# A change to a kernel

A Trainium2 kernel in Tile for eight cores. Each change is traced through the code before it is run; then its result is given, and at the end why.

## The inputs

From the reference program:

~~~python
kernel_name = 'mk_decoder_postln_d1_seqx_r4_12008f'
~~~

The reference program's inputs, by name, type and shape, before any split over the cores:

~~~text
x: bfloat16 [16, 256, 256]
ctx_1024: bfloat16 [16, 256, 256]
L0_attn_W_in: bfloat16 [1024, 256]
L0_attn_b_in: bfloat16 [1024]
L0_attn_conv_w: bfloat16 [512, 1, 4]
L0_attn_conv_b: bfloat16 [512]
L0_attn_W_ssm: bfloat16 [32, 512]
L0_attn_b_ssm: bfloat16 [32]
L0_attn_A: bfloat16 [32, 32]
L0_attn_Bv: bfloat16 [32]
L0_attn_Cv: bfloat16 [32]
L0_attn_Dv: bfloat16 [512]
L0_attn_W_out: bfloat16 [256, 512]
L0_attn_b_out: bfloat16 [256]
L0_xattn_Wq: bfloat16 [256, 256]
L0_xattn_bq: bfloat16 [256]
L0_xattn_Wk: bfloat16 [256, 256]
L0_xattn_bk: bfloat16 [256]
L0_xattn_Wv: bfloat16 [256, 256]
L0_xattn_bv: bfloat16 [256]
L0_xattn_Wo: bfloat16 [256, 256]
L0_xattn_bo: bfloat16 [256]
L0_ffn_Wr: bfloat16 [256, 8]
L0_ffn_W1: bfloat16 [8, 256, 1024]
L0_ffn_W2: bfloat16 [8, 1024, 256]
~~~

## The kernel

This version passes the check below. Lines that stand in the diff are not repeated here, as marked.

~~~python
from concourse import mybir
import concourse.bass as bass
from concourse.replica_groups import get_cc_xor_peer_info
F32 = mybir.dt.float32
BF = mybir.dt.bfloat16
I32 = mybir.dt.int32
I16 = mybir.dt.int16
AF = mybir.ActivationFunctionType
OP = mybir.AluOpType
ET = mybir.EngineType
AX = mybir.AxisListType
EPS = 1e-5
CAP = 640.0
def input_shard_spec():
    rows = (("core_a", "core_b", "hbm"), None, None)
    return {"x": rows, "ctx_1024": rows}
def kernel(tc, ins, outs):
    with tc.sbuf_pool(name="sb", bufs=1) as pool:
        with tc.manual_schedule(engines={ET.PE, ET.Activation, ET.DVE, ET.Pool}):
            _body(tc, ins, outs[0], pool)
def _body(tc, ins, out, pool):
    nc = tc.nc
    V, S, T, G, SY = nc.vector, nc.scalar, nc.tensor, nc.gpsimd, nc.sync
    m = "L0_attn_"
    a = "L0_xattn_"
    f = "L0_ffn_"
    def sb(shape, dt, name, **k):
        return pool.tile(shape, dt, name=name, **k)
    xf = ins["x"][:, :, :].flatten_outer_dims()
    cf = ins["ctx_1024"][:, :, :].flatten_outer_dims()
    ones = sb([128, 128], BF, "ones")
    V.memset(ones[:], 1.0)
    xT = sb([128, 2, 512], BF, "xT")
    SY.dma_start_transpose(out=xT[:], in_=xf)
    winT = sb([128, 2, 1024], BF, "winT")
    SY.dma_start_transpose(out=winT[:, :, 0:512], in_=ins[m + "W_in"][0:512, :])
    SY.dma_start_transpose(out=winT[:, :, 512:1024], in_=ins[m + "W_in"][512:1024, :])
    wssmT = sb([128, 4, 32], BF, "wssmT")
    SY.dma_start_transpose(out=wssmT[:], in_=ins[m + "W_ssm"][:, :])
    woutT = sb([128, 4, 512], BF, "woutT")
    SY.dma_start_transpose(out=woutT[:, :, 0:256], in_=ins[m + "W_out"][:, :])
    cwb = sb([128, 16], BF, "cwb")
    pra = sb([12, 128], BF, "pra")
    prb = sb([10, 128], BF, "prb")
    Aw = sb([32, 32], BF, "Aw")
    BC = sb([32, 2], BF, "BC")
    bsr = sb([1, 32], BF, "bsr")
    ident = sb([128, 128], BF, "ident")
# ... lines 49 to 58 stand in the diff
        G.dma_start(out=bsr[:], in_=ins[m + "b_ssm"][:].unsqueeze(0))
        G.dma_start(out=prb[0:4, :], in_=ins[m + "Dv"][:].rearrange("(c p) -> c p", p=128))
        G.dma_start(out=prb[4:6, :], in_=ins[a + "bq"][:].rearrange("(c p) -> c p", p=128))
        G.dma_start(out=prb[6:8, :], in_=ins[a + "bk"][:].rearrange("(c p) -> c p", p=128))
        G.dma_start(out=prb[8:10, :], in_=ins[a + "bv"][:].rearrange("(c p) -> c p", p=128))
    ctxT = sb([128, 2, 512], BF, "ctxT")
    SY.dma_start_transpose(out=ctxT[:], in_=cf)
    wT = {}
# ... lines 67 to 79 stand in the diff
    w2 = sb([128, 8, 8, 256], BF, "w2")
    for e in range(8):
        SY.dma_start(out=w1[:, e, :, :], in_=ins[f + "W1"][e, :, :].rearrange("(k p) f -> p k f", p=128))
        SY.dma_start(out=w2[:, e, :, :], in_=ins[f + "W2"][e, :, :].rearrange("(k p) d -> p k d", p=128))
    S.preload_act_table(AF.Silu)
    xhp = sb([128, 4, 2, 260], BF, "xhp")
    V.memset(xhp[:, :, :, 0:3], 0.0)
    vpad = sb([32, 388], BF, "vpad")
# ... lines 88 to 94 stand in the diff
    dg = sb([128, 16, 128], BF, "dg", tag="dg")
# ... lines 96 to 136 stand in the diff
                T.transpose(ps[:, k * 256 + i * 128:k * 256 + i * 128 + 128], x1[:, 2 * b + i, k * 128:k * 128 + 128], ident[:])
    def q_mm(b, gi, ps):
        for k in range(2):
            T.matmul(ps, wT["Wq"][:, k, gi * 128:gi * 128 + 128], x1T[:, k, b * 256:b * 256 + 256], start=(k == 0), stop=(k == 1))
    with tc.psum_pool(name="psf", bufs=1) as pf:
        def bank(name, dt=F32):
            return pf.tile([128, 512 if dt == F32 else 1024], dt, name=name, tag="p", bufs=8)
        def chain(i):
            n = 1 << i
            ps = bank("pw_ps")
            cur, nxt = pq[i % 2], pq[(i + 1) % 2]
            if n < 128:
                T.matmul(ps[0:32, 0:32], cur[:, 1, :], cur[:, 0, :], start=True, stop=True)
                T.matmul(ps[0:32, 32:64], cur[:, 0, :], cur[:, 1, :], start=True, stop=True)
            T.matmul(ps[0:32, 64:64 + n], cur[:, 1, :], vv[:, 0:n], start=True, stop=True)
            if n < 128:
                V.tensor_copy(nxt[:].rearrange("p a b -> p (a b)"), ps[0:32, 0:64])
            V.tensor_copy(vv[:, n:2 * n], ps[0:32, 64:64 + n])
        def diag(eng, c):
            for i in range(4 * c, 4 * c + 4):
                eng.tensor_scalar(dg[:, i, :], ident[:], cwf[:, i:i + 1], None, op0=OP.mult)
        def xh_mm(c):
            ps = bank("xh_ps")
            for k in range(2):
                T.matmul(ps[:], winT[:, k, c * 128:c * 128 + 128], xT[:, k, :], start=(k == 0), stop=(k == 1))
            dst = xhp[:, c, :, 3:259]
            if c % 2:
                S.activation(dst, ps[:].rearrange("p (b t) -> p b t", b=2), AF.Identity, bias=pr[:, c:c + 1])
            else:
                V.tensor_scalar(dst, ps[:].rearrange("p (b t) -> p b t", b=2), pr[:, c:c + 1], None, op0=OP.add)
        def gate(c):
            ps = bank("gt_ps")
            for k in range(2):
                T.matmul(ps[:], winT[:, k, 512 + c * 128:640 + c * 128], xT[:, k, :], start=(k == 0), stop=(k == 1))
            S.activation(sg[:, c, :], ps[:], AF.Silu, bias=pr[:, 4 + c:5 + c])
        def conv(c):
            ps = bank("cv_ps")
            for k in range(4):
                T.matmul(ps[:], dg[:, c * 4 + k, :], xhp[:, c, :, k:k + 256], start=(k == 0), stop=(k == 3))
# ... lines 176 to 236 stand in the diff
            if eng is S:
                S.activation(kT[:, gi, eo, :], kps[gi][:], AF.Identity, scale=emask[:, eo:eo + 1],
# ... lines 239 to 315 stand in the diff
        sct, pet, avt, mvs, wop, lgp = {}, {}, {}, {}, {}, {}
        def scores(i):
            b, gi, eo, ra = units[i]
            sct[i] = sc = pa.tile([128, 2, 512], F32, name="sc", tag="sc", bufs=2)
            for kt in range(2):
                for r2 in range(2):
                    q = slice(32 * (2 * ra + r2), 32 * (2 * ra + r2) + 32)
                    ks = slice(b * 256 + kt * 128, b * 256 + kt * 128 + 128)
                    T.matmul(sc[:, r2, kt * 256:kt * 256 + 256], kT[q, gi, eo, ks], qT[q, gi, b * 256:b * 256 + 256], start=True, stop=True)
        def expo(i):
            pet[i] = sb([128, 2, 512], BF, "pexp", bufs=3)
            S.activation(pet[i][:], sct[i][:], AF.Exp)
        def av_alloc(b):
            avt[b] = [pa.tile([128, 512], F32, name=f"av{qt}", tag=f"av{qt}", bufs=1) for qt in range(2)]
        def avmm(i):
            b, gi, eo, ra = units[i]
            if i % 8 == 0:
                av_alloc(b)
            for r2 in range(2):
                h = gi * 8 + 2 * (2 * ra + r2) + eo
                for qt in range(2):
                    for kt in range(2):
                        T.matmul(avt[b][qt][:, h * 17:h * 17 + 17], pet[i][:, r2, kt * 256 + qt * 128:kt * 256 + qt * 128 + 128],
                                 vaug[:, b * 2 + kt, h, :], start=(kt == 0), stop=(kt == 1))
        def warm(b, n):
            for _ in range(n):
                T.matmul(avt[b][1][:, 272:512], ones[:], dg[:, 0:2, 0:120], start=True, stop=True)
        def post_norm(b, k, qts=(0, 1)):
            for qt in qts:
                avv = avt[b][qt][:, k * 136:k * 136 + 136].rearrange("p (h d) -> p h d", d=17)
                rz = sb([128, 8], F32, "rz", bufs=2)
                V.reciprocal(rz[:], avv[:, :, 16])
                V.tensor_tensor(osb[:, 2 * b + qt, k * 128:k * 128 + 128].rearrange("p (h d) -> p h d", d=16), avv[:, :, 0:16],
                                rz[:].unsqueeze(2).broadcast_to([128, 8, 16]), op=OP.mult)
        def post_ot(b, k, eng):
            ps = mm_ps("ot_ps", BF)
            for i in range(2):
                T.transpose(ps[:, i * 128:i * 128 + 128], osb[:, 2 * b + i, k * 128:k * 128 + 128], ident[:])
            dst = oT[:, 2 * b:2 * b + 2, k, :]
            src = ps[:, 0:256].rearrange("p (j t) -> p j t", j=2)
            if eng is V:
                V.tensor_copy(dst, src)
            else:
                S.activation(dst, src, AF.Copy)
        def post_wo(b):
            mvs[b] = mv = mv_tile("mv2")
            wop[b] = []
# ... lines 363 to 373 stand in the diff
        def post_x2t(b, eng):
            for i in range(2):
                ps = mm_ps("x2t_ps", BF)
                for k in range(2):
                    T.transpose(ps[:, k * 128:k * 128 + 128], x2[:, 2 * b + i, k * 128:k * 128 + 128], ident[:])
                dst = x2T[:, :, (2 * b + i) * 128:(2 * b + i) * 128 + 128]
                src = ps[:, 0:256].rearrange("p (k t) -> p k t", k=2)
                if eng is V or (eng is None and i == 0):
# ... lines 382 to 398 stand in the diff
            V.tensor_copy(x1T[:, :, 256:512], ps[:, 0:512].rearrange("p (k t) -> p k t", k=2))
        def f_q():
            for gi in range(2):
# ... lines 402 to 411 stand in the diff
            expo(i)
            if i + 2 < 16:
                scores(i + 2)
            avmm(i)
# ... lines 416 to 446 stand in the diff
    with tc.psum_pool(name="psm", bufs=1) as pm_:
        def f1_ps(name, dt=F32):
            return pm_.tile([128, 2, 512] if dt == F32 else [128, 2048], dt, name=name, tag="f1", bufs=3)
        def f2_ps(name, i, dt=F32):
            return pm_.tile([128, 512] if dt == F32 else [128, 1024], dt, name=name, tag=f"f2{i}", bufs=1)
        w8b = w8[:].unsqueeze(1).broadcast_to([128, 4, 8])
        wps = f1_ps("wps")
# ... lines 454 to 463 stand in the diff
        V.tensor_reduce(m8[:], e8[:], AX.X, OP.max)
        oh = sb([128, 4, 8], BF, "oh")
        V.tensor_tensor(oh[:], e8[:], bc8(m8[:]), op=OP.is_equal)
        ltm = sb([128, 4, 8], BF, "ltm")
        V.tensor_tensor(ltm[:], w8b, bc8(m8[:]), op=OP.is_lt)
# ... lines 469 to 475 stand in the diff
        for j in range(4):
            T.matmul(rc[:, 8:16], ones[:], ltm[:, j, :], start=(j == 0), stop=(j == 3))
        T.matmul(rk[:, 0:32], tri[:], oh[:].rearrange("p j e -> p (j e)"), start=True, stop=False)
        for q in range(1, 4):
            T.matmul(rk[:, 8 * q:32], ones[:], oh[:, 0:4 - q, :].rearrange("p j e -> p (j e)"), start=False, stop=False)
        for j in range(4):
            T.matmul(rk[:, 0:32], ones[:], ltm[:, j, :].unsqueeze(1).broadcast_to([128, 4, 8]), start=False, stop=(j == 3))
        ci = sb([1, 16], I32, "ci")
        cnt = sb([128, 8], F32, "cnt")
        V.tensor_scalar(ci[:, 0:8], rc[0:1, 0:8], 1.0, None, op0=OP.max)
        V.tensor_copy(ci[:, 8:16], rc[0:1, 8:16])
        S.activation(cnt[:], rc[:, 0:8], AF.Copy)
        rko = sb([128, 4, 8], F32, "rko")
        V.tensor_tensor(rko[:], rk[:, 0:32].rearrange("p (j e) -> p j e", e=8), oh[:], op=OP.mult)
        off = sb([128, 8], F32, "off")
        pos = sb([128, 4], F32, "pos")
        V.tensor_reduce(pos[:], rko[:], AX.X, OP.add)
        V.tensor_copy(off[:], rc[:, 8:16])
        P = sb([128, 4, 512], BF, "P", tag="sg")
        for j in range(4):
            V.tensor_scalar(P[:, j, :], iot[:], pos[:, j:j + 1], None, op0=OP.is_equal)
        warm2(8)
        allc = sb([128, 8, 8], F32, "allc")
        with tc.collective(replica_groups=[list(range(8))], shared_outs=[allc[:]], sems=1) as cc:
            (recv,) = cc.sems
            cc.remote_dma_broadcast_einops(allc[:], cnt[:], remote_sem=recv, repeat="R p f -> S p R f")
            cc.wait_inc(recv, 16, acquire=[allc[:]])
        why = "expert counts of 512 tokens, clamped to at least 1, and their prefix sums"
        regs = {}
        for eng, et in ((S, ET.Activation), (T, ET.PE), (G, ET.Pool), (V, ET.DVE)):
            src = ci[0:1, 8:16] if eng is G else ci[0:1, 0:16] if eng is V else ci[0:1, 0:8]
            _, regs[et] = nc.values_load_multi_w_load_instructions(
                src, engines=(et,), min_val=0, max_val=512, skip_runtime_bounds_check_because=why)
        nPE, nACT, nDVE = [list(regs[e])[0:8] for e in (ET.PE, ET.Activation, ET.DVE)]
        ofs = list(regs[ET.DVE])[8:16]
        ofp = list(regs[ET.Pool])
        sT = [T.shape_register(e) for e in range(8)]
        sS = [S.shape_register(e) for e in range(8)]
        sV = [V.shape_register(e) for e in range(8)]
        for h in range(2):
            es = range(4 * h, 4 * h + 4)
            T.move_shape([sT[e] for e in es], [[(1, nPE[e])] for e in es])
            S.move_shape([sS[e] for e in es], [[(1, nACT[e]), (512, 2)] for e in es])
            V.move_shape([sV[e] for e in es], [[(1, nDVE[e]), (512, 2)] for e in es])
        sS1 = [S.shape_register(8 + e) for e in range(8)]
        for h in range(2):
            es = range(4 * h, 4 * h + 4)
            S.move_shape([sS1[e] for e in es], [[(1, nACT[e])] for e in es])
        for k in range(2):
            ps = f2_ps("xs_ps", k)
            for j in range(4):
                T.matmul(ps[:], x2[:, j, k * 128:k * 128 + 128], P[:, j, :], start=(j == 0), stop=(j == 3))
            if k:
                V.tensor_copy(xsT[:, k, 0:512], ps[:])
# ... lines 530 to 541 stand in the diff
            return xsT[:, k, 0:512] if e == 0 else xe[e % 4][:, k, :]
        def load_x(e, eng, o):
            eng.tensor_copy(xe[e % 4][:], xsT[:, :, bass.ds(o[e], 512)])
        def ffn1(e, q):
            ps = f1_ps("f1")
            for i in range(2):
                ft = 2 * q + i
                for k in range(2):
# ... lines 550 to 556 stand in the diff
        def ffn2(e, dm):
            ps = f2_ps("f2", dm)
            for ft in range(8):
                T.matmul(ps[:].shape_from_register(sT[e]), w2[:, e, ft, dm * 128:dm * 128 + 128],
                         he[e % 2][:, ft, :].shape_from_register(sT[e]), start=(ft == 0), stop=(ft == 7))
            dst = yT[:, dm, 0:512] if e == 0 else ye[e % 2][:, dm, :]
            S.activation(dst.shape_from_register(sS1[e]), ps[:].shape_from_register(sS1[e]), AF.Copy)
            if dm == 1 and e > 0:
# ... lines 565 to 579 stand in the diff
            V.tensor_reduce(ge[:], gm[:].rearrange("p r e -> p e r"), AX.X, OP.add)
            V.tensor_tensor(ge[:], ge[:], off[:], op=OP.subtract)
            gt = sb([128, 4, 8], F32, "gt")
            V.tensor_tensor(gt[:], oh[:], ge[:].unsqueeze(1).broadcast_to([128, 4, 8]), op=OP.mult)
            gr = sb([128, 4], F32, "gr")
            V.tensor_reduce(gr[:], gt[:], AX.X, OP.add)
            V.tensor_tensor(gr[:], gr[:], pos[:], op=OP.add)
            kept = sb([128, 4], F32, "kept")
            V.tensor_scalar(kept[:], gr[:], CAP, None, op0=OP.is_lt)
            V.tensor_scalar(cx[:], kept[:], -1.0, 2.0, op0=OP.mult, op1=OP.add)
            V.tensor_tensor(cy[:], kept[:], pm[:], op=OP.mult)
            for j in range(4):
                G.tensor_scalar(xa[:, j, :], x2[:, j, :], cx[:, j:j + 1], None, op0=OP.mult)
        load_x(1, V, ofs)
        for q in range(4):
            ffn1(0, q)
        load_x(2, V, ofs)
        load_x(3, G, ofp)
        for e in range(8):
            n = e + 1
            if n < 8:
                ffn1(n, 0)
                ffn1(n, 1)
                ffn1(n, 2)
            ffn2(e, 0)
            if n < 8:
                ffn1(n, 3)
            ffn2(e, 1)
# ... lines 608 to 614 stand in the diff
        for st in range(4):
            for k in range(2):
                T.transpose(yp[st // 2][:, (st % 2) * 256 + k * 128:(st % 2) * 256 + k * 128 + 128], yT[:, k, st * 128:st * 128 + 128], ident[:])
        V.tensor_copy(ys[:, 0:2, :].rearrange("p s d -> p (s d)"), yp[0][:, 0:512])
        S.activation(ys[:, 2:4, :].rearrange("p s d -> p (s d)"), yp[1][:, 0:512], AF.Copy)
# ... lines 620 to 628 stand in the diff
                for arm in tc.SwitchCoreId([ET.Pool], n=128):
                    r = arm.logical % 8
                    if r == 0:
                        if j == 0:
                            cc.wait_entry_barrier(synchronizes=[every[0][:]])
                        tot = sum(bin(get_cc_xor_peer_info(arm.logical + q, q, node_id_4=arm.node_id_4).peer_dma_mask).count("1") for q in range(1, 8))
                        cc.wait_inc(cc.sems[j], tot, acquire=[every[j][:]])
                    else:
                        p = get_cc_xor_peer_info(arm.logical, r, node_id_4=arm.node_id_4)
                        cc.remote_dma(every[j][:, r, :], fin[:, j, :], remote_sem=cc.sems[j], pid=p.peer_pid,
                                      routing_id=p.peer_routing_id, dma_engine_mask=p.peer_dma_mask)
                SY.dma_start(out=of[:, 0, j, :], in_=fin[:, j, :])
                SY.dma_start(out=of[:, 1:8, j, :], in_=every[j][:, 1:8, :])
            mv3 = {}
            for jp in range(2):
                mv3[jp] = mv_tile("mv3")
                for i in range(2):
                    j = 2 * jp + i
                    ps = ups[j]
                    for st in range(4):
# ... lines 649 to 655 stand in the diff
                    ln_apply(fin[:, j, :], pre3[:, j, :], mv3[jp], i)
                    send(j)
~~~

## The check

Each version is built for the chip and then run in the instruction-level simulator with its race detector on. The run must end, and the outputs must be finite and agree with the reference within bounds. A version can fail by a data race, a semaphore race, a deadlock, NaN or inf, wrong values, a read of memory that it has not written, or a refusal by the build. The simulator fills memory that was never written with NaN and refuses most reads of bytes that still belong to an earlier tile. Tile gives a tile its slot at its first write; tiles of one tag take their slots in the order in which the code first writes them, while other ready work may be reordered; a deadlock over slots is found when the kernel is built. The race detector takes semaphore waits and drains, with what follows from them, as order. Queue order serves between TensorE's matmuls and transposes, except in the row-tile case below; on another engine it does not order a compute instruction's write after an earlier compute instruction's read, whatever the distance. It also counts as data races, when nothing orders them, two engines on one PSUM bank and 32-partition quadrant, reads included; two matmuls from different row tiles of one tiling mode into one bank and quadrant; and two Pool instructions in which different Q7 cores both read or both write the same 16 partitions, the cores being counted from each operand's start partition. A wait on an engine's compute instruction covers its earlier compute instructions. Most reads of SBUF or PSUM bytes last written under another tensor's name are refused, padding included.

## Change 1, to the kernel above

~~~diff
--- before.py
+++ after.py
@@ -49,10 +49,10 @@
     G.affine_select(out=ident[:], in_=ones[:], pattern=[[1, 128]], compare_op=OP.is_equal, fill=0.0,
                     base=0, channel_multiplier=-1)
     with nc.allow_non_contiguous_dma(reason="small parameters"):
+        S.dma_start(out=Aw[:], in_=ins[m + "A"][:, :])
+        G.dma_start(out=BC[:, 0:1], in_=ins[m + "Cv"][:].unsqueeze(1))
         S.dma_start(out=cwb[:].rearrange("p (c k) -> p c k", k=4),
                     in_=ins[m + "conv_w"][:, 0, :].rearrange("(c p) k -> p c k", p=128))
-        G.dma_start(out=Aw[:], in_=ins[m + "A"][:, :])
-        G.dma_start(out=BC[:, 0:1], in_=ins[m + "Cv"][:].unsqueeze(1))
         S.dma_start(out=pra[0:8, :], in_=ins[m + "b_in"][:].rearrange("(c p) -> c p", p=128))
         S.dma_start(out=pra[8:12, :], in_=ins[m + "conv_b"][:].rearrange("(c p) -> c p", p=128))
         G.dma_start(out=BC[:, 1:2], in_=ins[m + "Bv"][:].unsqueeze(1))
@@ -67,13 +67,13 @@
     for n in ("Wk", "Wv", "Wq", "Wo"):
         wT[n] = sb([128, 2, 256], BF, n + "T")
     SY.dma_start_transpose(out=wT["Wk"][:], in_=ins[a + "Wk"][:, :])
-    rows = sb([128, 2, 256], BF, "rows")
+    rows = sb([1, 2, 256], BF, "rows")
     xn = sb([128, 4, 256], BF, "xn")
     SY.dma_start(out=xn[:], in_=xf.rearrange("(j p) d -> p j d", p=128))
-    SY.dma_start(out=rows[:, 0, :], in_=ins[m + "b_out"][:].unsqueeze(0).broadcast_to([128, 256]))
+    SY.dma_start(out=rows[:, 0, :], in_=ins[m + "b_out"][:].unsqueeze(0))
     for n in ("Wv", "Wq", "Wo"):
         SY.dma_start_transpose(out=wT[n][:], in_=ins[a + n][:, :])
-    SY.dma_start(out=rows[:, 1, :], in_=ins[a + "bo"][:].unsqueeze(0).broadcast_to([128, 256]))
+    SY.dma_start(out=rows[:, 1, :], in_=ins[a + "bo"][:].unsqueeze(0))
     wr = sb([128, 2, 8], BF, "wr")
     SY.dma_start(out=wr[:], in_=ins[f + "Wr"][:, :].rearrange("(k p) e -> p k e", p=128))
     w1 = sb([128, 8, 2, 1024], BF, "w1")
@@ -88,7 +88,6 @@
     V.memset(vpad[:, 0:131], 0.0)
     emask = sb([128, 2], F32, "emask")
     par = sb([128, 1], I32, "par")
-    nhalf = sb([128, 2], F32, "nhalf")
     vaug = sb([128, 4, 16, 17], BF, "vaug")
     cwf = sb([128, 16], F32, "cwf")
     pr = sb([128, 22], F32, "pr")
@@ -96,41 +95,40 @@
     xs = sb([128, 4, 512], BF, "xs")
     sg = sb([128, 4, 512], BF, "sg", tag="sg")
     g = sb([128, 4, 512], BF, "g", tag="g")
-    xb = sb([128, 4, 256], F32, "xb", tag="xb")
+    ident2 = sb([128, 128], BF, "ident2")
     kT = sb([128, 2, 2, 512], BF, "kT")
-    bo = sb([128, 256], F32, "bo")
+    bob = sb([1, 256], BF, "bob")
     s = sb([128, 4], F32, "s")
     u = sb([128, 4, 32], BF, "u")
     kp = sb([128, 384], BF, "kp")
     bqk = sb([128, 6], F32, "bqk")
-    bvc = sb([128, 2, 128], BF, "bvc")
+    bvb = sb([128, 2], BF, "bvb")
     bcf = sb([32, 2], F32, "bcf")
     vv = sb([32, 256], F32, "vv")
     pq = [sb([32, 2, 32], F32, f"pq{i}") for i in range(2)]
     x1 = sb([128, 4, 256], BF, "x1")
-    x1b = sb([128, 4, 256], BF, "x1b")
     x1T = sb([128, 2, 512], BF, "x1T")
     qT = sb([128, 2, 512], BF, "qT")
     pre1 = sb([128, 4, 256], F32, "pre1", tag="pre1")
     def ln_stats(src, mv, i):
         st = sb([128, 6], F32, "lnst", bufs=3)
         V.bn_stats(out=st[:], in_=src)
-        V.bn_aggr(out=mv[:, i, :], in_=st[:])
-    def ln_rstd(mv):
-        V.tensor_scalar(mv[:, :, 1], mv[:, :, 1], EPS, None, op0=OP.add)
-        G.tensor_tensor(mv[:, :, 1], mv[:, :, 1], nhalf[:], op=OP.pow)
+        V.bn_aggr(out=mv[i][:], in_=st[:])
+        G.tensor_scalar(mv[i][:, 1:2], mv[i][:, 1:2], EPS, -0.5, op0=OP.add, op1=OP.pow)
     def ln_apply(dst, src, mv, i):
-        V.tensor_scalar(dst, src, mv[:, i, 0:1], mv[:, i, 1:2], op0=OP.subtract, op1=OP.mult)
+        V.tensor_scalar(dst, src, mv[i][:, 0:1], mv[i][:, 1:2], op0=OP.subtract, op1=OP.mult)
     def mv_tile(nm):
-        return sb([128, 2, 2], F32, nm, bufs=2)
+        return [sb([128, 2], F32, nm, bufs=4) for _ in range(2)]
     def ln1_pre(j, z, mv):
         p = pre1[:, j, :]
-        V.scalar_tensor_tensor(p, z[:, 0:256], s[:, j:j + 1], xb[:, j, :], op0=OP.mult, op1=OP.add)
-        V.tensor_tensor(p, p, z[:, 256:512], op=OP.add)
+        V.scalar_tensor_tensor(p, z[:, 0:256], s[:, j:j + 1], z[:, 256:512], op0=OP.mult, op1=OP.add)
         ln_stats(p, mv, j % 2)
     def z_mm(j, ps):
         for c in range(4):
             T.matmul(ps[:], g[:, c, j * 128:j * 128 + 128], woutT[:, c, :], start=(c == 0), stop=(c == 3))
+            if c == 2:
+                T.matmul(ps[:, 256:512], ident2[:], xn[:, j, :], start=False, stop=False)
+                T.matmul(ps[:, 256:512], ones[0:1, :], rows[0:1, 0, :], start=False, stop=False)
     def x1_tr(b, ps):
         for i in range(2):
             for k in range(2):
@@ -176,61 +174,63 @@
             S.activation(xs[:, c, :], ps[:], AF.Silu, bias=pr[:, 8 + c:9 + c])
         def gmul(c):
             V.tensor_tensor(g[:, c, :], xs[:, c, :], sg[:, c, :], op=OP.mult)
+        V.tensor_copy(pq[0][:, 1, :], Aw[:])
+        V.transpose(pq[0][:, 0, :], pq[0][:, 1, :])
+        V.tensor_copy(vv[:, 0:1], BC[:, 0:1])
+        V.tensor_copy(cwf[:], cwb[:])
         wrm = bank("wrm")
-        for i in range(34):
+        for i in range(28):
             T.matmul(wrm[:, 0:128], ones[:], ones[:], start=True, stop=True)
+        chain(0)
         ps = bank("pr_ps", BF)
         T.transpose(ps[:, 0:12], pra[:], ident[0:12, 0:12])
         V.tensor_copy(pr[:, 0:12], ps[:, 0:12])
-        V.tensor_copy(cwf[:], cwb[:])
         diag(G, 2)
         diag(G, 3)
         xh_mm(0)
-        V.tensor_copy(pq[0][:, 1, :], Aw[:])
-        V.transpose(pq[0][:, 0, :], pq[0][:, 1, :])
-        V.tensor_copy(vv[:, 0:1], BC[:, 0:1])
+        chain(1)
         xh_mm(1)
         diag(V, 0)
         xh_mm(2)
         xh_mm(3)
-        chain(0)
+        chain(2)
         gate(0)
         diag(V, 1)
-        chain(1)
+        chain(3)
         gate(1)
         conv(0)
-        chain(2)
+        chain(4)
         gmul(0)
         conv(1)
-        chain(3)
+        chain(5)
         gmul(1)
         ps = bank("prb_ps", BF)
         T.transpose(ps[:, 0:10], prb[:], ident[0:10, 0:10])
         V.tensor_copy(pr[:, 12:22], ps[:, 0:10])
+        G.tensor_scalar(ident2[:], ident[:], 2.0, None, op0=OP.mult)
         for c in range(4):
             G.tensor_scalar(woutT[:, c, 256:512], woutT[:, c, 0:256], pr[:, 12 + c:13 + c], None, op0=OP.mult)
         gate(2)
-        chain(4)
+        chain(6)
         gate(3)
         G.iota(par[:], [[0, 1]], base=0, channel_multiplier=1)
-        G.memset(nhalf[:], -0.5)
         G.memset(vaug[:, :, :, 16:17], 1.0)
         conv(2)
-        chain(5)
+        chain(7)
+        V.tensor_copy(bcf[:], BC[:])
+        V.tensor_scalar(vpad[:, 131:387], vv[:], bcf[:, 1:2], None, op0=OP.mult)
         gmul(2)
-        for j in range(2):
-            V.scalar_tensor_tensor(xb[:, j, :], xn[:, j, :], 2.0, rows[:, 0, :], op0=OP.mult, op1=OP.add)
         conv(3)
         S.preload_act_table(AF.Exp)
-        chain(6)
         V.tensor_scalar(par[:], par[:], 16, None, op0=OP.bitwise_and)
         V.tensor_scalar(emask[:, 1:2], par[:], 1.0 / 16, None, op0=OP.mult)
         V.tensor_scalar(emask[:, 0:1], emask[:, 1:2], -1.0, 1.0, op0=OP.mult, op1=OP.add)
         V.tensor_scalar(bqk[:, 0:2], pr[:, 16:18], 0.25, None, op0=OP.mult)
         for gi in range(2):
             V.tensor_scalar(bqk[:, 2 + 2 * gi:4 + 2 * gi], emask[:], pr[:, 18 + gi:19 + gi], None, op0=OP.mult)
-        kps = [bank("k_ps") for _ in range(2)]
+        kps, kr, ups = [None, None], bank("kr_ps"), bank("u_ps")
         def k_mm(gi):
+            kps[gi] = bank("k_ps")
             for k in range(2):
                 T.matmul(kps[gi][:], wT["Wk"][:, k, gi * 128:gi * 128 + 128], ctxT[:, k, :], start=(k == 0), stop=(k == 1))
         def k_ev(gi, eo, eng):
@@ -239,77 +239,88 @@
                              bias=bqk[:, 2 + 2 * gi + eo:3 + 2 * gi + eo])
             else:
                 V.tensor_scalar(kT[:, gi, eo, :], kps[gi][:], pr[:, 18 + gi:19 + gi], emask[:, eo:eo + 1], op0=OP.add, op1=OP.mult)
+        for k0 in range(4):
+            T.matmul(kr[32 * k0:32 * k0 + 32, 0:384], ident[0:32, 0:32], vpad[:, 3 - k0:387 - k0], start=True, stop=True)
+        S.activation(kp[:], kr[:, 0:384], AF.Copy)
         k_mm(0)
-        chain(7)
-        V.tensor_copy(bcf[:], BC[:])
-        V.tensor_scalar(vpad[:, 131:387], vv[:], bcf[:, 1:2], None, op0=OP.mult)
+        k_mm(1)
         gmul(3)
-        ups = bank("u_ps")
         for k0 in range(4):
             o = ups[32 * k0:32 * k0 + 32, 0:128]
             for c in range(4):
                 T.matmul(o, wssmT[:, c, :], xs[:, c, k0::4], start=(c == 0), stop=False)
             T.matmul(o, bsr[:], ones[0:1, :], start=False, stop=True)
         V.tensor_copy(u[:].rearrange("p a b -> p (a b)"), ups[:, 0:128])
-        kr = bank("kr_ps")
-        for k0 in range(4):
-            T.matmul(kr[32 * k0:32 * k0 + 32, 0:384], ident[0:32, 0:32], vpad[:, 3 - k0:387 - k0], start=True, stop=True)
-        S.activation(kp[:], kr[:, 0:384], AF.Copy)
-        z01 = [bank("z_ps") for _ in range(2)]
-        z_mm(0, z01[0])
-        z_mm(1, z01[1])
+        k_ev(0, 0, S)
+        k_ev(0, 1, V)
         sps = bank("s_ps")
+        zp = [bank("z_ps") for _ in range(4)]
+        z_mm(0, zp[0])
         for k1 in range(32):
             T.matmul(sps[:, 0:4], kp[:, 128 - 4 * k1:256 - 4 * k1], u[:, :, k1], start=(k1 == 0), stop=False)
         for k1 in range(32):
             T.matmul(sps[:, 1:4:2], kp[:, 256 - 4 * k1:384 - 4 * k1], u[:, 0::2, k1], start=False, stop=(k1 == 31))
         V.tensor_copy(s[:], sps[:, 0:4])
-        k_mm(1)
-        k_ev(0, 0, S)
-        k_ev(0, 1, S)
+        z_mm(1, zp[1])
         mva = mv_tile("mv1")
-        ln1_pre(0, z01[0], mva)
-        ln1_pre(1, z01[1], mva)
-        ln_rstd(mva)
-        for j in range(4):
+        ln1_pre(0, zp[0], mva)
+        ln1_pre(1, zp[1], mva)
+        z_mm(2, zp[2])
+        z_mm(3, zp[3])
+        k_ev(1, 0, S)
+        k_ev(1, 1, S)
+        for jp in range(2):
             ps = bank("v_ps")
-            for k in range(2):
-                T.matmul(ps[:, 0:256], ctxT[:, k, j * 128:j * 128 + 128], wT["Wv"][:, k, :], start=(k == 0), stop=(k == 1))
-            S.activation(vaug[:, j, :, 0:16], ps[:, 0:256].rearrange("p (h d) -> p h d", d=16), AF.Copy)
-        for k in range(2):
-            V.tensor_copy(bvc[:, k, :], pr[:, 20 + k:21 + k].broadcast_to([128, 128]))
-        bop = bank("bo_ps")
-        for k in range(2):
-            T.matmul(bop[:, 0:256], bvc[:, k, :], wT["Wo"][:, k, :], start=(k == 0), stop=(k == 1))
-        V.tensor_tensor(bo[:], bop[:, 0:256], rows[:, 1, :], op=OP.add)
-        k_ev(1, 0, S)
+            for i in range(2):
+                for k in range(2):
+                    j = 2 * jp + i
+                    T.matmul(ps[:, i * 256:i * 256 + 256], ctxT[:, k, j * 128:j * 128 + 128], wT["Wv"][:, k, :], start=(k == 0), stop=(k == 1))
+            S.activation(vaug[:, 2 * jp:2 * jp + 2, :, 0:16], ps[:].rearrange("p (j h d) -> p j h d", j=2, d=16), AF.Copy)
         for j in (0, 1):
             ln_apply(x1[:, j, :], pre1[:, j, :], mva, j % 2)
-            G.tensor_tensor(x1b[:, j, :], x1[:, j, :], bo[:], op=OP.add)
-        z23 = [bank(f"z{j}_ps") for j in (2, 3)]
-        z_mm(2, z23[0])
-        z_mm(3, z23[1])
+        wrm = bank("wrm")
+        for i in range(4):
+            T.matmul(wrm[:], ones[:], xT[:, 0, :], start=True, stop=True)
         ps = bank("x1t_ps", BF)
         x1_tr(0, ps)
-        S.activation(x1T[:, :, 0:256], ps[:, 0:512].rearrange("p (k t) -> p k t", k=2), AF.Copy)
-        for j in range(2, 4):
-            V.scalar_tensor_tensor(xb[:, j, :], xn[:, j, :], 2.0, rows[:, 0, :], op0=OP.mult, op1=OP.add)
-        mvb = mv_tile("mv1")
-        ln1_pre(2, z23[0], mvb)
+        S.activation(x1T[:, 0, 0:256], ps[:, 0:256], AF.Copy)
+        V.tensor_copy(x1T[:, 1, 0:256], ps[:, 256:512])
         qps = [bank("q_ps") for _ in range(2)]
+        for i in range(2):
+            T.matmul(wrm[:], ones[:], xT[:, 0, :], start=True, stop=True)
         for gi in range(2):
             q_mm(0, gi, qps[gi][:, 0:256])
         S.activation(qT[:, 0, 0:256], qps[0][:, 0:256], AF.Identity, scale=0.25, bias=bqk[:, 0:1])
         V.tensor_scalar(qT[:, 1, 0:256], qps[1][:, 0:256], pr[:, 16 + 1:16 + 2], 0.25, op0=OP.add, op1=OP.mult)
-        k_ev(1, 1, V)
-        ln1_pre(3, z23[1], mvb)
-        ln_rstd(mvb)
+        mvb = mv_tile("mv1")
+        ln1_pre(2, zp[2], mvb)
+        ln1_pre(3, zp[3], mvb)
     x2 = sb([128, 4, 256], BF, "x2")
     x2T = sb([128, 2, 512], BF, "x2T")
     osb = sb([128, 4, 256], BF, "osb")
     oT = sb([128, 4, 2, 128], BF, "oT")
-    lg = sb([128, 4, 8], F32, "lg")
     units = [(b, gi, eo, ra) for b in range(2) for gi in range(2) for eo in range(2) for ra in range(2)]
+    tri = sb([128, 128], BF, "tri")
+    G.affine_select(out=tri[:], in_=ones[:], pattern=[[1, 128]], compare_op=OP.is_gt, fill=0.0,
+                    base=0, channel_multiplier=-1)
+    iot = sb([128, 512], I16, "iot")
+    G.iota(iot[:], [[1, 512]], base=0, channel_multiplier=0, allow_small_or_imprecise_dtypes=True)
+    w8 = sb([128, 8], F32, "w8")
+    G.iota(w8[:], [[-1, 8]], base=8, channel_multiplier=0, allow_small_or_imprecise_dtypes=True)
+    xsT = sb([128, 2, 1024], BF, "xsT")
+    G.memset(xsT[:, :, 512:1024], 0.0)
+    ye = [sb([128, 2, 512], BF, f"ye{i}") for i in range(2)]
+    for t in ye:
+        G.memset(t[:], 0.0)
+    msk = sb([128, 8, 8], F32, "msk")
+    G.iota(msk[:], [[1, 8], [-1, 8]], base=0, channel_multiplier=0, allow_small_or_imprecise_dtypes=True)
+    G.tensor_scalar(msk[:], msk[:], 0.0, None, op0=OP.is_gt)
+    every = [sb([128, 8, 256], BF, f"every{j}") for j in range(4)]
+    for t in every:
+        G.memset(t[:], 0.0)
+    mk = sb([128, 8], F32, "mk")
+    pid = G.partition_id()
+    G.tensor_copy(mk[:].unsqueeze(1), msk[:, bass.ds(pid, 1), :])
     with tc.psum_pool(name="psa", bufs=1) as pa:
         def mm_ps(name, dt=F32):
             return pa.tile([128, 512 if dt == F32 else 1024], dt, name=name, tag="mm", bufs=2)
@@ -363,11 +374,11 @@
             for i in range(2):
                 ps = mm_ps("wo_ps")
                 wop[b].append(ps)
-                T.matmul(ps[:, 0:256], ident[:], x1b[:, 2 * b + i, :], start=True, stop=False)
+                T.matmul(ps[:, 0:256], ident[:], x1[:, 2 * b + i, :], start=True, stop=False)
+                T.matmul(ps[:, 0:256], ones[0:1, :], bob[:], start=False, stop=False)
                 for k in range(2):
                     T.matmul(ps[:, 0:256], oT[:, 2 * b + i, k, :], wT["Wo"][:, k, :], start=False, stop=(k == 1))
                 ln_stats(ps[:, 0:256], mv, i)
-            ln_rstd(mv)
         def post_x2(b):
             for i in range(2):
                 ln_apply(x2[:, 2 * b + i, :], wop[b][i][:, 0:256], mvs[b], i)
@@ -382,17 +393,15 @@
                     V.tensor_copy(dst, src)
                 else:
                     S.activation(dst, src, AF.Copy)
-        def post_lg(b):
-            ps = mm_ps("lg_ps")
-            for i in range(2):
-                j = 2 * b + i
-                for k in range(2):
-                    T.matmul(ps[:, i * 8:i * 8 + 8], x2T[:, k, j * 128:j * 128 + 128], wr[:, k, :], start=(k == 0), stop=(k == 1))
-            V.tensor_copy(lg[:, 2 * b:2 * b + 2, :], ps[:, 0:16].rearrange("p (j e) -> p j e", e=8))
         def f_ln1():
             for j in (2, 3):
                 ln_apply(x1[:, j, :], pre1[:, j, :], mvb, j % 2)
-                G.tensor_tensor(x1b[:, j, :], x1[:, j, :], bo[:], op=OP.add)
+        def f_bo():
+            V.tensor_copy(bvb[:], pr[:, 20:22])
+            ps = mm_ps("bo_ps")
+            for k in range(2):
+                T.matmul(ps[0:1, 0:256], bvb[:, k:k + 1], wT["Wo"][:, k, :], start=(k == 0), stop=(k == 1))
+            V.tensor_tensor(bob[:], ps[0:1, 0:256], rows[:, 1, :], op=OP.add)
         def f_x1t():
             ps = mm_ps("x1tb_ps", BF)
             x1_tr(1, ps)
@@ -402,10 +411,10 @@
                 ps = mm_ps("qb_ps")
                 q_mm(1, gi, ps[:, 0:256])
                 V.tensor_scalar(qT[:, gi, 256:512], ps[:, 0:256], pr[:, 16 + gi:17 + gi], 0.25, op0=OP.add, op1=OP.mult)
-        fill = {0: f_ln1, 2: f_x1t, 3: f_q,
+        fill = {0: f_ln1, 1: f_bo, 2: f_x1t, 3: f_q,
                 4: lambda: post_norm(0, 0), 5: lambda: post_ot(0, 0, V), 7: lambda: post_norm(0, 1), 9: lambda: post_ot(0, 1, V),
                 10: lambda: post_wo(0), 11: lambda: post_x2(0), 12: lambda: (post_x2t(0, V), post_norm(1, 0)),
-                13: lambda: (post_ot(1, 0, V), post_lg(0))}
+                13: lambda: post_ot(1, 0, V)}
         scores(0)
         scores(1)
         for i in range(16):
@@ -416,31 +425,36 @@
             warm(i // 8, 2)
             if i in fill:
                 fill[i]()
+        def sc_ps(name, dt=F32):
+            t = pa.tile([128, 2, 512] if dt == F32 else [128, 2, 1024], dt, name=name, tag="sc", bufs=2)
+            return t[:, 0, :]
         post_norm(1, 1)
+        mv = mv_tile("mv2")
+        wo = []
         warm(1, 4)
-        post_ot(1, 1, S)
-        warm(1, 2)
-        post_wo(1)
-        warm(1, 10)
-        post_x2(1)
-        post_x2t(1, None)
-        warm(1, 2)
-        post_lg(1)
-    tri = sb([128, 128], BF, "tri")
-    G.affine_select(out=tri[:], in_=ones[:], pattern=[[1, 128]], compare_op=OP.is_gt, fill=0.0,
-                    base=0, channel_multiplier=-1)
-    iot = sb([128, 512], I16, "iot")
-    G.iota(iot[:], [[1, 512]], base=0, channel_multiplier=0, allow_small_or_imprecise_dtypes=True)
-    w8 = sb([128, 8], F32, "w8")
-    G.iota(w8[:], [[-1, 8]], base=8, channel_multiplier=0, allow_small_or_imprecise_dtypes=True)
-    xsT = sb([128, 2, 1024], BF, "xsT")
-    G.memset(xsT[:, :, 512:1024], 0.0)
-    ye = [sb([128, 2, 512], BF, f"ye{i}") for i in range(2)]
-    for t in ye:
-        G.memset(t[:], 0.0)
-    msk = sb([128, 8, 8], F32, "msk")
-    G.iota(msk[:], [[1, 8], [-1, 8]], base=0, channel_multiplier=0, allow_small_or_imprecise_dtypes=True)
-    G.tensor_scalar(msk[:], msk[:], 0.0, None, op0=OP.is_gt)
+        for i in range(2):
+            ps = mm_ps("ot_ps", BF)
+            T.transpose(ps[:, 0:128], osb[:, 2 + i, 128:256], ident[:])
+            if i:
+                V.tensor_copy(oT[:, 2 + i, 1, :], ps[:, 0:128])
+            else:
+                S.activation(oT[:, 2 + i, 1, :], ps[:, 0:128], AF.Copy)
+        for i in range(2):
+            ps = sc_ps("wo_ps")
+            wo.append(ps)
+            T.matmul(ps[:, 0:256], ident[:], x1[:, 2 + i, :], start=True, stop=False)
+            T.matmul(ps[:, 0:256], ones[0:1, :], bob[:], start=False, stop=False)
+            for k in range(2):
+                T.matmul(ps[:, 0:256], oT[:, 2 + i, k, :], wT["Wo"][:, k, :], start=False, stop=(k == 1))
+            ln_stats(ps[:, 0:256], mv, i)
+        warm(1, 8)
+        for i in range(2):
+            ln_apply(x2[:, 2 + i, :], wo[i][:, 0:256], mv, i)
+            ps = mm_ps("x2t_ps", BF)
+            for k in range(2):
+                T.transpose(ps[:, k * 128:k * 128 + 128], x2[:, 2 + i, k * 128:k * 128 + 128], ident[:])
+            S.activation(x2T[:, :, (2 + i) * 128:(2 + i) * 128 + 128], ps[:, 0:256].rearrange("p (k t) -> p k t", k=2), AF.Copy)
+        warm(1, 3)
     yT = sb([128, 2, 1024], BF, "yT", tag="dg")
     def bc8(t):
         return t.unsqueeze(2).broadcast_to([128, 4, 8])
@@ -454,10 +468,15 @@
         def warm2(n):
             for _ in range(n):
                 T.matmul(wps[:, 0, :], ones[:], qT[:, 0, :], start=True, stop=True)
+        lgp = f2_ps("lg_ps", 0)
+        for j in range(4):
+            for k in range(2):
+                T.matmul(lgp[:, j * 8:j * 8 + 8], x2T[:, k, j * 128:j * 128 + 128], wr[:, k, :], start=(k == 0), stop=(k == 1))
+        lg = lgp[:, 0:32].rearrange("p (j e) -> p j e", e=8)
         mx = sb([128, 4], F32, "mx")
-        V.tensor_reduce(mx[:], lg[:], AX.X, OP.max)
+        V.tensor_reduce(mx[:], lg, AX.X, OP.max)
         dl = sb([128, 4, 8], F32, "dl")
-        V.tensor_tensor(dl[:], lg[:], bc8(mx[:]), op=OP.subtract)
+        V.tensor_tensor(dl[:], lg, bc8(mx[:]), op=OP.subtract)
         e8 = sb([128, 4, 8], F32, "e8")
         V.scalar_tensor_tensor(e8[:], dl[:], 0.0, w8b, op0=OP.is_ge, op1=OP.mult)
         m8 = sb([128, 4], F32, "m8")
@@ -469,7 +488,7 @@
         el = sb([128, 4, 8], F32, "el")
         S.activation(el[:], dl[:], AF.Exp)
         warm2(8)
-        rk = f2_ps("rk_ps", 0)
+        rk = f1_ps("rk_ps")[:, 0, :]
         rc = f2_ps("rc_ps", 1)
         for j in range(4):
             T.matmul(rc[:, 0:8], ones[:], oh[:, j, :], start=(j == 0), stop=(j == 3))
@@ -530,12 +549,14 @@
             else:
                 S.activation(xsT[:, k, 0:512], ps[:], AF.Copy)
         PT = sb([128, 4, 512], BF, "PT", tag="g")
-        ptp = f1_ps("PT_ps", BF)
-        for st in range(4):
+        def pt_part(st):
+            ptp = f1_ps("PT_ps", BF)
             for j in range(4):
-                T.transpose(ptp[:, st * 512 + j * 128:st * 512 + j * 128 + 128], P[:, j, st * 128:st * 128 + 128], ident[:])
-        for h in range(2):
-            S.activation(PT[:, 2 * h:2 * h + 2, :].rearrange("p s t -> p (s t)"), ptp[:, h * 1024:h * 1024 + 1024], AF.Copy)
+                T.transpose(ptp[:, j * 128:j * 128 + 128], P[:, j, st * 128:st * 128 + 128], ident[:])
+            if st % 2:
+                V.tensor_copy(PT[:, st, :], ptp[:, 0:512])
+            else:
+                S.activation(PT[:, st, :], ptp[:, 0:512], AF.Copy)
         xe = [sb([128, 2, 512], BF, f"xe{i}") for i in range(4)]
         he = [sb([128, 8, 512], BF, f"he{i}") for i in range(2)]
         def xin(e, k):
@@ -550,7 +571,7 @@
                     T.matmul(ps[:, i, :].shape_from_register(sT[e]), w1[:, e, k, ft * 128:ft * 128 + 128],
                              xin(e, k).shape_from_register(sT[e]), start=(k == 0), stop=(k == 1))
             hv = he[e % 2][:, 2 * q:2 * q + 2, :]
-            if q % 2 or e == 0:
+            if q % 2:
                 V.tensor_scalar(hv.shape_from_register(sV[e]), ps[:].shape_from_register(sV[e]), 0.0, None, op0=OP.max)
             else:
                 S.activation(hv.shape_from_register(sS[e]), ps[:].shape_from_register(sS[e]), AF.Relu)
@@ -565,15 +586,12 @@
                 V.tensor_copy(yT[:, :, bass.ds(ofs[e], 512)], ye[e % 2][:])
         cx = sb([128, 4], F32, "cx")
         cy = sb([128, 4], F32, "cy")
-        xa = sb([128, 4, 256], F32, "xa", tag="xb")
+        xa = sb([128, 4, 256], F32, "xa")
         def capacity():
             sz = sb([128, 4], F32, "sz")
             V.tensor_reduce(sz[:], el[:], AX.X, OP.add)
             pm = sb([128, 4], F32, "pm")
             V.reciprocal(pm[:], sz[:])
-            pid = V.partition_id()
-            mk = sb([128, 8], F32, "mk")
-            V.tensor_copy(mk[:].unsqueeze(1), msk[:, bass.ds(pid, 1), :])
             ge = sb([128, 8], F32, "ge")
             gm = sb([128, 8, 8], F32, "gm")
             V.tensor_tensor(gm[:], allc[:], mk[:].unsqueeze(2).broadcast_to([128, 8, 8]), op=OP.mult)
@@ -608,7 +626,9 @@
             if 4 <= e + 3 < 8:
                 x = e + 3
                 load_x(x, *((V, ofs) if x % 2 == 0 else (G, ofp)))
-            if e == 4:
+            if 1 <= e <= 4:
+                pt_part(e - 1)
+            if e == 3:
                 capacity()
         ys = sb([128, 4, 256], BF, "ys")
         yp = [f2_ps("y_ps", h, BF) for h in range(2)]
@@ -620,9 +640,6 @@
         fin = sb([128, 4, 256], BF, "fin")
         pre3 = sb([128, 4, 256], F32, "pre3", tag="pre1")
         of = out[:, :, :].flatten_outer_dims().rearrange("(r j p) d -> p r j d", r=8, p=128)
-        every = [sb([128, 8, 256], BF, f"every{j}") for j in range(4)]
-        for t in every:
-            G.memset(t[:], 0.0)
         ups = [f1_ps("un_ps")[:, 0, :] for _ in range(3)] + [f2_ps("un_ps", 0)[:]]
         with tc.collective(replica_groups=[list(range(8))], shared_outs=[t[:] for t in every], sems=4) as cc:
             def send(j):
@@ -649,7 +666,6 @@
                         T.matmul(ps[:, 0:256], PT[:, st, j * 128:j * 128 + 128], ys[:, st, :], start=(st == 0), stop=(st == 3))
                     V.scalar_tensor_tensor(pre3[:, j, :], ps[:, 0:256], cy[:, j:j + 1], xa[:, j, :], op0=OP.mult, op1=OP.add)
                     ln_stats(pre3[:, j, :], mv3[jp], i)
-                ln_rstd(mv3[jp])
             for jp in range(2):
                 for i in range(2):
                     j = 2 * jp + i
~~~

### Trace

1. The diff, hunk by hunk.
   - The DMAs of `Aw` and `BC` move earlier, and `Aw` goes to the ScalarE queue.
   - `rows` shrinks to one partition.
   - `nhalf`, `xb`, `bo`, `bvc` and `x1b` go. `ident2`, `bob` and `bvb` come.
   - `ln_stats` does the rstd itself on Pool, and `mv_tile` returns two tiles, bufs=4.
   - `ln1_pre` becomes one VectorE instruction. `z_mm` gains two matmuls into columns 256:512.
   - The `psf` body is reordered: chains earlier, `kr`/`ups`/`zp` banks, paired `v_ps`, new `wrm` matmuls.
   - Constants, `every` and `mk` are set up before `psa`.
   - `post_wo` uses `x1` plus `bob`, and `f_bo` is new.
   - The `psa` tail is rewritten with `sc_ps` on tag "sc".
   - `lg` stays in PSUM as `lgp` (tag f20), and `rk` goes to tag f1.
   - `PT` is split into `pt_part`. ReLU for e=0 alternates engines. `xa` loses its tag. `capacity` moves to e=3.

2. Are the DMAs and `rows` consistent? `rows` is [1,2,256]; `rows[:, 0, :]` and `rows[:, 1, :]` are [1,256], and both sources are unsqueezed to [1,256]. The readers are `rows[0:1, 0, :]` in `z_mm` and `rows[:, 1, :]` in `f_bo`. All written before use; closed.

3. Do the chains still cover `vv`? `pq[0]` and `vv[:, 0:1]` are written before `chain(0)`. Chain i writes `vv[:, n:2n]`: i=0 column 1, i=3 columns 8 to 15, i=7 columns 128 to 255. All eight calls are present, and `vpad[:, 131:387]` follows `chain(7)`. The `kr` matmuls read up to column 386, and the memset covers 0:131. Closed.

4. Does `z_mm` accumulate properly? At c=0 the start covers all 512 columns, setting bits there. At c=2 `ident2` adds 2·xn to 256:512, the K=1 matmul adds b_out, and c=3 adds last. `ident2` is written by Pool from `ident`, before `z_mm(0)` in code order. The sum is z·D + 2x + b_out, which takes over what `xb` held. The arithmetic closes.

5. Does the new `ln1_pre` take legal operands? The line is `V.scalar_tensor_tensor(p, z[:, 0:256], s[:, j:j + 1], z[:, 256:512], op0=OP.mult, op1=OP.add)`. The argument `z` is `zp[0]`, from `bank("z_ps")`, a tile of `tc.psum_pool(name="psf", bufs=1)`. So in0 is 256 fp32 columns of a PSUM bank, and in1 is the other 256 of the same bank; `s` is an SBUF pointer scalar. The old pair of lines each had one PSUM tensor: `z[:, 0:256]` with SBUF `xb`, then SBUF `p` with `z[:, 256:512]`.
   The Trainium skill's page on PSUM states that a VectorE instruction may take at most one tensor input from PSUM, and that with two the second reads as zeros. Pointer scalars are exempt, and so are two load/find pairs, neither of which is this instruction. All four calls, j=0 to 3, break the rule. If it were executed as on the chip, 2x, the bias and the D term would vanish from `pre1`, so x1 would be badly wrong. An operand check at the build would stop it first.

6. Can the `psf` slots run out? First writes in order: kr, k0, k1, ups, zp0, sps, zp1, zp2 make eight. zp3 takes a slot such as kr's, freed by the `kp` copy. The two `v_ps` follow the `k_ev` reads and the copy of `ups`. zp2 and zp3 stay to the end; wrm, x1t and two q banks fit in the slots of zp0, sps, zp1 and k1, whose readers stand earlier. No cycle.

7. Do the LN tiles recycle safely? `mv1` is taken twice, `mv2` twice, `mv3` twice, two tiles each: four each with bufs=4. The Pool instruction reads and writes `mv[i][:, 1:2]` in SBUF, and `ln_apply` reads afterwards; Tile draws that dependence. Closed.

8. `f_bo` runs at i=1 and `post_wo(0)` at i=10, so `bob` is written before use. Its sum has one PSUM input, `ps[0:1, 0:256]`, and SBUF `rows`. `post_wo(0)` holds both "mm" slots until i=11, and no other fill stands between. Closed.

9. Tail: `sc_ps` needs both "sc" slots, freed by `expo(14)` and `expo(15)`. `oT[:, 2+i, 0, :]` comes from the fill at 13 and `oT[:, 2+i, 1, :]` from the new copies. Two `ot_ps` and two `x2t_ps` share "mm" in turn. Closed.

10. `psm`: three f1 slots of two banks plus f20 and f21 make eight banks. `wps` holds an f1 slot until its last `warm2` matmul finishes and `rk` holds one until its reader finishes; `lgp` frees f20 after `dl`, before `xs_ps` for k=0. `V.tensor_tensor(dl[:], lg, bc8(mx[:]), ...)` has one PSUM input, as `mx` is in SBUF. `pt_part(0..3)` at e=1 to 4 writes all four slices of `PT` before the unpermute matmuls. Closed.

11. `every` is zeroed before `psa`, still ahead of the collective; `mk` is made on Pool and read in `capacity`. At e=0, q even goes to ScalarE with `sS[0]`, already moved. Closed. Freed tiles (`xb` 4 KiB, `bo` 1 KiB, `x1b` 2 KiB per partition) cover the untagged `xa` and the small new tiles.

12. Weighing: the slots, bits and order all close. The one certain fault is step 5, met by all four token tiles on every schedule. A refusal of an operand that the hardware does not allow would precede any numbers; failing that, wrong values would follow. The printed lines do not show whether the build checks this, which leaves some chance of a pass. The forecast is a refusal by the build.

Verdict before the run: the build refuses it (chance of passing: 30 in 100).

### Result

The version was refused by the build.

~~~text
AssertionError: scalar_tensor_tensor: in0 and in1 cannot both be in PSUM; an instruction reads at most one non-scalar input from PSUM (copy one to SBUF first)
~~~

## Trying a fix

Step 5 found this. The message's in0 and in1 are `z[:, 0:256]` and `z[:, 256:512]` in `ln1_pre`, both in one `z_ps` bank. One half has to reach SBUF first; ScalarE can put it in `p`, leaving VectorE its single sum and keeping the folded matmuls.

~~~diff
--- before.py
+++ after.py
@@ -122,5 +122,6 @@
     def ln1_pre(j, z, mv):
         p = pre1[:, j, :]
-        V.scalar_tensor_tensor(p, z[:, 0:256], s[:, j:j + 1], z[:, 256:512], op0=OP.mult, op1=OP.add)
+        S.activation(p, z[:, 256:512], AF.Copy)
+        V.scalar_tensor_tensor(p, z[:, 0:256], s[:, j:j + 1], p, op0=OP.mult, op1=OP.add)
         ln_stats(p, mv, j % 2)
     def z_mm(j, ps):
~~~

Only `z[:, 0:256]` remains a PSUM tensor input. VectorE waits for the copy through `p`, so the two engines never read the bank together. No tile is added, and each copy needs only matmuls that stand earlier, so no slot cycle appears. The refusal stopped the build early; a second fault, such as the `OP.pow` immediate on Pool or the space total, could have been hidden. A pass is likelier than not. Chance of passing: 72 in 100.

The patched version was refused by the build.

~~~text
AssertionError: tensor_scalar on nc.gpsimd: op0=add and op1=pow must each be one of bypass, add, subtract, mult, max, min, is_equal, is_gt, is_ge, is_le, is_lt, the Pool engine's TENSOR_SCALAR op set (neuron-cc: NCC_IXCG966 "Instruction engine check failed (Pool)"; a bit-vector op pair is a Vector-engine-only form there, NCC_IBIR766). not_equal and the bit-vector ops run on nc.vector.tensor_scalar; divide, pow, mod and abs_max on neither engine's tensor_scalar
~~~

### A second try, on top of the first

The operand refusal is gone, so the first try's cause was right; a second fault that it hid now shows. The message refuses `tensor_scalar` on `nc.gpsimd` with op0=add and op1=pow, and says that pow runs on neither engine's `tensor_scalar`. That is the line in `ln_stats` with `EPS, -0.5, op0=OP.add, op1=OP.pow`, which change 1 wrote when it dropped `nhalf` and `ln_rstd`. Step 7 passed it on its dependences alone. The passing kernel raised to the power with `G.tensor_tensor` and a tile of -0.5. A repair can supply that exponent tile, set before the first statistics, and split the line in two. Both halves can stay on Pool, one per token tile, as the change intended. No other printed line uses `OP.pow`.

~~~diff
--- before.py
+++ after.py
@@ -89,4 +89,5 @@
     emask = sb([128, 2], F32, "emask")
     par = sb([128, 1], I32, "par")
+    nhalf = sb([128, 1], F32, "nhalf")
     vaug = sb([128, 4, 16, 17], BF, "vaug")
     cwf = sb([128, 16], F32, "cwf")
@@ -115,5 +116,6 @@
         V.bn_stats(out=st[:], in_=src)
         V.bn_aggr(out=mv[i][:], in_=st[:])
-        G.tensor_scalar(mv[i][:, 1:2], mv[i][:, 1:2], EPS, -0.5, op0=OP.add, op1=OP.pow)
+        G.tensor_scalar(mv[i][:, 1:2], mv[i][:, 1:2], EPS, None, op0=OP.add)
+        G.tensor_tensor(mv[i][:, 1:2], mv[i][:, 1:2], nhalf[:], op=OP.pow)
     def ln_apply(dst, src, mv, i):
         V.tensor_scalar(dst, src, mv[i][:, 0:1], mv[i][:, 1:2], op0=OP.subtract, op1=OP.mult)
@@ -216,4 +218,5 @@
         gate(3)
         G.iota(par[:], [[0, 1]], base=0, channel_multiplier=1)
+        G.memset(nhalf[:], -0.5)
         G.memset(vaug[:, :, :, 16:17], 1.0)
         conv(2)
~~~

Add with no second operation is in the Pool set that the message lists, and `tensor_tensor` with pow passed before. All operands start at partition 0, so each Q7 core touches only its own partitions. `nhalf` is 4 bytes of data per partition and is set before `ln1_pre(0)`. The build has still not been passed, so the space total, a race or a third refusal may remain. A pass is somewhat likelier than not. Chance of passing: 73 in 100.

The patched version passed the check.

The run confirms the two cures together: ScalarE brings `z[:, 256:512]` to SBUF, and `nhalf` supplies the exponent. No run tested the three edits of this try apart; the patched version was not run on a chip. The patch cures both faults. It gives up part of what the change merged: four ScalarE copies are added, one per token tile, beside the single VectorE sum, and each rstd takes two Pool instructions. The folded matmuls and the per-tile rstd on Pool stay.

## Why change 1 failed

The Trainium skill's page on PSUM states the deciding rule: a VectorE instruction takes at most one tensor input from PSUM, and pointer scalars do not count. Before the change, SBUF `xb` and then SBUF `p` kept each instruction to one.

The second rule comes from the build: pow is not an operation of `tensor_scalar` on either engine. The old `ln_rstd` added `EPS` on VectorE and took the power with `G.tensor_tensor`.

On a chip. The build refuses this version, so no program exists and nothing reaches a chip.

The trace in hindsight. Step 5 decided the first refusal, and it settles the doubt left in step 12, whether the build checks this: it does.

Step 6 stands. The eight banks that it lists are first written in that order. Earlier banks, such as those of the `pr_ps`, gate and convolution tiles, share the same eight slots of tag "p", so the eight take slots that those have freed. The conclusion, no cycle, is borne out by the patched version, which keeps this order of banks and adds a ScalarE copy among the readers of each `zp` bank.

Step 7 closed the Pool line with `op1=OP.pow` on ordering alone. The ordering holds, but the operation is not allowed, so "The one certain fault is step 5" in step 12 missed a second one, which the first refusal hid.

To carry over. When a change gives a VectorE instruction new inputs, by a merge or otherwise, trace every tensor input to its pool and count those in PSUM: only one is allowed, and pointer scalars and the two load pairs of step 5 do not count. When a change puts an operation into a `tensor_scalar`, alone or merged with another, check also that the engine's form of it has that operation.
